# A change to a kernel

A Trainium2 kernel in raw Bass. Each change is traced through the code before it is run; then its result is given, and at the end why.

## The inputs

From the reference program:

~~~python
kernel_name = 'mk_adaln_d1_jaxref_r8_7e6d00'
_drawn_inputs = setup_inputs
def setup_inputs(seed: int=0):
    np.random.seed(seed)
    _w = jnp.asarray
    def _L0_attn_setup():
        import jax, jax.numpy as jnp
        import numpy as np
        B, S, D = (8, 256, 128)
        EPS = 1e-07
        def _loc_weights(steps):
            idx = jnp.arange(steps)
            location = jnp.abs(idx[None, :] - idx[:, None]).astype(jnp.float32)
            lw = 1.0 / (location + EPS) * (location != 0).astype(jnp.float32)
            return lw
        key = jax.random.key(seed)
        kx, kw = jax.random.split(key)
        x = jax.random.normal(kx, (B, S, D), dtype=jnp.float32)
        limit = float(np.sqrt(6.0 / (D + D)))
        W = jax.random.uniform(kw, (D, D), dtype=jnp.float32, minval=-limit, maxval=limit)
        b = jnp.zeros((D,), dtype=jnp.float32)
        return {'x': x, 'W': W, 'b': b}
    _L0_attn_in = _L0_attn_setup()
    def _L0_ffn_setup():
        import jax, jax.numpy as jnp
        import numpy as np
        D_MODEL, D_FF, N_EXPERTS, TOP_K = (128, 512, 8, 2)
        BATCH, SEQ = (2, 256)
        key = jax.random.key(seed)
        ks = jax.random.split(key, 10)
        s = 0.02
        return {'x': jax.random.normal(ks[0], (BATCH, SEQ, D_MODEL), jnp.float32), 'Wg': jax.random.normal(ks[1], (D_MODEL, N_EXPERTS), jnp.float32) * s, 'W1': jax.random.normal(ks[2], (N_EXPERTS, D_MODEL, D_FF), jnp.float32) * s, 'b1': jnp.zeros((N_EXPERTS, D_FF), jnp.float32), 'W2': jax.random.normal(ks[3], (N_EXPERTS, D_FF, D_MODEL), jnp.float32) * s, 'b2': jnp.zeros((N_EXPERTS, D_MODEL), jnp.float32), 'Ws1': jax.random.normal(ks[4], (D_MODEL, D_FF), jnp.float32) * s, 'bs1': jnp.zeros((D_FF,), jnp.float32), 'Ws2': jax.random.normal(ks[5], (D_FF, D_MODEL), jnp.float32) * s, 'bs2': jnp.zeros((D_MODEL,), jnp.float32)}
    _L0_ffn_in = _L0_ffn_setup()
    _L0_c = _w((lambda *s: np.random.randn(*s).astype(np.float32) * 0.05)(8, 128))
    _L0_wmod = _w((lambda *s: np.random.randn(*s).astype(np.float32) * 0.05)(128, 6 * 128) * 128 ** (-0.5))
    _d = {'L0_attn_x': _L0_attn_in['x'], 'L0_attn_W': _L0_attn_in['W'], 'L0_attn_b': _L0_attn_in['b'], 'L0_ffn_Wg': _L0_ffn_in['Wg'], 'L0_ffn_W1': _L0_ffn_in['W1'], 'L0_ffn_b1': _L0_ffn_in['b1'], 'L0_ffn_W2': _L0_ffn_in['W2'], 'L0_ffn_b2': _L0_ffn_in['b2'], 'L0_ffn_Ws1': _L0_ffn_in['Ws1'], 'L0_ffn_bs1': _L0_ffn_in['bs1'], 'L0_ffn_Ws2': _L0_ffn_in['Ws2'], 'L0_ffn_bs2': _L0_ffn_in['bs2'], 'L0_c': _L0_c, 'L0_wmod': _L0_wmod}
    _x0 = _d['L0_attn_x']
    _d['L0_attn_x'] = jax.random.normal(jax.random.fold_in(jax.random.key(seed), 1), (8, 1024, 128), dtype=_x0.dtype)
    del _x0
    return _d
def setup_inputs(seed=0):
    import zlib
    import numpy as np
    out = dict(_drawn_inputs(seed))
    spreads = {'L0_attn_b': (0.0, 0.8),
     'L0_ffn_b1': (0.0, 0.8),
     'L0_ffn_b2': (0.0, 0.462),
     'L0_ffn_bs1': (0.0, 0.8),
     'L0_ffn_bs2': (0.0, 0.336)}
    factors = {'L0_attn_W': 8.0,
     'L0_ffn_Wg': 2.872,
     'L0_ffn_W1': 5.207,
     'L0_ffn_W2': 4.073,
     'L0_ffn_Ws1': 3.706,
     'L0_ffn_Ws2': 2.849}
    for name, (base, spread) in spreads.items():
        noise = np.random.default_rng([zlib.crc32(name.encode()), seed]).standard_normal(out[name].shape)
        drawn = base * np.exp(spread * noise) if base else spread * noise
        out[name] = jnp.asarray(drawn.astype(out[name].dtype))
    for name, factor in factors.items():
        out[name] = (out[name] * factor).astype(out[name].dtype)
    return out
~~~

## The kernel

This version passes the check below. Parts that the changes do not touch are left out, as marked.

~~~python
from contextlib import ExitStack
import numpy as np
# ... lines 3 to 8 stand in the diff
ACT = mybir.ActivationFunctionType
AX = mybir.AxisListType
P = 128
B, S, D = 8, 1024, 128
G = S // P
T = B * S
E, F = 8, 512
C = F // P
TILE = 512
K = TILE // P
REGION = T + TILE
ROW = D + 2
ROW_TILES = 2 * T // TILE + E - 1
SPARE = E * REGION
X_ROWS = SPARE + TILE
Z_ROWS = 2 * T
NOWHERE = 2 * Z_ROWS
W2_AT, B1_AT, B2_AT = F, F + C * D, F + C * D + C
PACK = B2_AT + D
MOD = 6 * D
EPS_ATT = 1e-7
EPS_LN = 1e-5
SHARED_TILES = T // TILE
FRONT = 8
RING = 3
assert ROW_TILES % RING == 0
class Chain:
    def __init__(self, eng, sem, start):
        self.eng, self.sem, self.start, self.n = eng, sem, start, 0
    def __call__(self, ins, wait=True):
        ins.then_inc(self.sem, 1)
        self.n += 1
        if wait:
            self.eng.wait_ge(self.sem, self.now())
    def now(self):
        return self.start + self.n
def adaln_moe(nc, x, c_t, wmod, w_att, b_att, wg, packs, out):
    with ExitStack() as ctx:
        def sb(name, shape, dt=F32):
            return ctx.enter_context(nc.sbuf_tensor(name, shape, dt))
        def ps(name, shape):
            return ctx.enter_context(nc.psum_tensor(name, shape, F32))
        def sem(name):
            return ctx.enter_context(nc.semaphore(name))
        rows_x = nc.dram_tensor("rows_x", [X_ROWS, ROW], F32).ap()
        rows_z = nc.dram_tensor("rows_z", [Z_ROWS, D], F32).ap()
        ident = sb("ident", [P, P])
        offdiag = sb("offdiag", [P, P])
        before = sb("before", [P, P])
        ones = sb("ones", [P, P])
        lw = sb("lw", [P, (2 * G - 1) * P])
        minus_half = sb("minus_half", [P, B * G])
        expert_no = sb("expert_no", [P, G, E])
        token_no = sb("token_no", [P, G])
        region_at = sb("region_at", [P, E])
        tile_no = sb("tile_no", [P, ROW_TILES, E])
# ... lines 65 to 76 stand in the diff
        h2_t = sb("h2_t", [D, T])
        lw_mask = h2_t[:, 0:(2 * G - 1) * P]
# ... lines 79 to 85 left out
        xhat = sb("xhat", [P, G, D])
        xhat2 = sb("xhat2", [P, G, D])
        res_tmp = sb("res_tmp", [P, G, D])
        silu_b = res_tmp
        half_sign = xhat2
        h_ones = sb("h_ones", [P, 2, G, D + 1])
# ... lines 92 to 102 stand in the diff
        top_i = sb("top_i", [P, G, E], U32)
# ... lines 104 to 108 left out
        carry = sb("carry", [P, E])
# ... lines 110 to 115 stand in the diff
        w_first = sb("w_first", [P, G])
        w_second = sb("w_second", [P, G])
# ... lines 118 to 126 left out
        tile_u = sb("tile_u", [P, ROW_TILES])
        tile_r = sb("tile_r", [P, ROW_TILES])
# ... lines 129 to 136 stand in the diff
        value = ps("value", [P, 3, 512])
        misc = ps("misc", [P, 512])
        yacc = [value[:, 0, :], value[:, 1, :], misc[:, :]]
        xt_ps = value[:, 2, :]
# ... lines 141 to 145 left out
        shared_loaded = sem("shared_loaded")
        const_ready = sem("const_ready")
        const_step = sem("const_step")
        places_passed = sem("places_passed")
# ... lines 150 to 155 stand in the diff
        col_ready = sem("col_ready")
        mod_ps_ready = sem("mod_ps_ready")
        mod_evac = sem("mod_evac")
# ... lines 159 to 171 left out
        score_ready = sem("score_ready")
# ... lines 173 to 184 left out
        ln2_xhat = sem("ln2_xhat")
        ln2_mod_step = sem("ln2_mod_step")
        ln2_h = sem("ln2_h")
        second_rows = sem("second_rows")
        h2t_ps_ready = sem("h2t_ps_ready")
# ... lines 190 to 193 left out
        route_step = sem("route_step")
# ... lines 195 to 199 left out
        carried = sem("carried")
        slots_ready = sem("slots_ready")
        scattered = sem("scattered")
# ... lines 203 to 205 left out
        padded = sem("padded")
# ... lines 207 to 213 stand in the diff
        y_evac = sem("y_evac")
        y_step = sem("y_step")
        y_ready = sem("y_ready")
        y_sent = [sem(f"y_sent{i}") for i in range(RING)]
# ... lines 218 to 224 stand in the diff
        x_v = x.rearrange("(b p g) d -> p b (g d)", b=B, p=P, g=G)
        out_v = out.rearrange("(b p g) d -> b p (g d)", b=B, p=P, g=G)
# ... lines 227 to 233 stand in the diff
                eng.wait_ge(on, count)
        def exists(b):
            return not isinstance(b, int) or 0 <= b < B
# ... lines 237 to 244 left out
        def wait_alone(eng, *waits):
            for on, v in waits:
                if not isinstance(v, int) or v > 0:
                    eng.wait_ge(on, v)
                    eng.sem_inc(places_passed, 1)
        @block.sync
        def _(sp):
# ... lines 252 to 261 left out
            sp.dma_start(rows_x[SPARE:X_ROWS, :].rearrange("(p k) r -> p (k r)", p=P),
                         pad_rows[:, :, :].rearrange("p k r -> p (k r)")).then_inc(padded, 16)
# ... lines 264 to 270 stand in the diff
                             rows_x[bass.ds(r, TILE), :].rearrange("(p k) r -> p (k r)", p=P)).then_inc(x_loaded[par], 16)
                sp.dma_start(w_exp[par][:, :], packs[bass.ds(e, 1), :, :].rearrange("e p n -> (e p) n")).then_inc(w_loaded[par], 16)
# ... lines 273 to 297 left out
        def _(pool):
# ... lines 299 to 348 left out
            def gate_rows(b, par):
                pool.wait_ge(ln1_xhat, b + 1)
                wait(pool, value_step, G * (b - 1))
                h = h_ones[:, par, :, 0:D]
                scale = mod[:, bass.ds(b, 1), 1, :].to_broadcast([P, G, D])
                shift_ = mod[:, bass.ds(b, 1), 0, :].to_broadcast([P, G, D])
                nc.gpsimd.tensor_tensor(h, xhat[:, :, :], scale, ALU.mult).then_inc(gate_step, 1)
                pool.wait_ge(gate_step, b + 1)
                nc.gpsimd.tensor_tensor(h, h, shift_, ALU.add).then_inc(gated, 1)
# ... lines 358 to 362 left out
            def expert_rows(b):
                pool.wait_ge(ln2_xhat, b + 1)
                pool.wait_ge(h2t_ps_ready, 2 * b + 2)
                wait(pool, scattered, 16 * 2 * G * b)
                wait(pool, second_rows, b)
                scale = mod[:, bass.ds(b, 1), 4, :].to_broadcast([P, G, D])
                shift_ = mod[:, bass.ds(b, 1), 3, :].to_broadcast([P, G, D])
# ... lines 370 to 378 stand in the diff
                        nc.gpsimd.indirect_dma_start(rows_x[:, :], bass.IndirectOffsetOnAxis(ap=slot[:, k, g:g + 1], axis=0),
                                                     rows[:, g, :], None).then_inc(scattered, 16)
            def batch(b, par):
# ... lines 382 to 388 left out
                if exists(b - 1):
                    rstd_2(b - 1)
# ... lines 391 to 409 stand in the diff
                    send(RING * i + par, par)
# ... lines 411 to 430 stand in the diff
            act.dma_start(c_sb[:, :], c_t).then_inc(cond_loaded, 16)
            act.dma_start(wmod_sb[:, :], wmod).then_inc(cond_loaded, 16)
# ... lines 433 to 436 left out
            nc.scalar.activation(silu[:, :], c_sb[:, :], ACT.Exp, scale=-1.0).then_inc(silu_exp, 1)
            def modulation(n0, n1):
# ... lines 439 to 445 stand in the diff
                wait_alone(act, (gated, b))
                for g in range(G):
                    at = b * G + g
# ... lines 449 to 464 left out
# ... lines 465 to 475 stand in the diff
                nc.scalar.activation(h2_t[:, bass.ds(b * S, S)], h2_ts[:, :], ACT.Copy).then_inc(h2t_kept, 1)
# ... lines 477 to 479 left out
            def batch(b, par):
# ... lines 481 to 494 stand in the diff
                weights(b, 4)
                if exists(b + 1):
# ... lines 497 to 508 left out
                if exists(b - 1):
# ... lines 510 to 557 stand in the diff
            dve.wait_ge(distance_ready, 1)
            lw_chain(nc.vector.scalar_tensor_tensor(out=lw[:, :], in0=lw_mask[:, :], scalar=-1.0, in1=lw_mask[:, :], op0=ALU.mult, op1=ALU.max))
# ... lines 560 to 586 left out
            nc.vector.tensor_copy(mod_col[:, 0:2, :].rearrange("p m b -> p (m b)"), misc[:, 0:2 * B])
# ... lines 588 to 595 stand in the diff
            shift_1(1, 2)
            def normalise_2(b):
                dve.wait_ge(ln2_rstd, b + 1)
                wait(dve, ln2_h, b)
                for g in range(G):
                    ins = nc.vector.tensor_scalar(xhat2[:, g, :], res[:, bass.ds(b * G + g, 1), :].rearrange("p o d -> p (o d)"),
# ... lines 602 to 607 stand in the diff
                nc.vector.tensor_tensor(prob[:, t % 4, :].rearrange("p (h n) -> p h n", h=2), score[:, 2 * (t % 2):2 * (t % 2) + 2, :],
                                        lw[:, at:at + S].rearrange("p (h n) -> p h n", h=2), ALU.mult).then_inc(score_used, 1)
            def clear_diagonal(b, t):
                dve.wait_ge(exp_done, G * b + t + 1)
                own = prob[:, t % 4, t * P:(t + 1) * P]
                nc.vector.tensor_tensor(own, own, offdiag[:, :], ALU.mult).then_inc(prob_ready, 1)
# ... lines 614 to 627 left out
            def choose(b):
# ... lines 629 to 650 left out
                ins.then_inc(chosen_ready, 1)
                assert step.n == CHOOSE, step.n
            def take_ranks(b):
                dve.wait_ge(rank_ps_ready, b + 1)
# ... lines 655 to 661 stand in the diff
                step(nc.vector.tensor_tensor(hot_1[:, :, :], hot_1[:, :, :], place[:, :, :], ALU.mult), wait=False)
                step(nc.vector.tensor_tensor(hot_2[:, :, :], hot_2[:, :, :], place[:, :, :], ALU.mult))
                step(nc.vector.tensor_reduce(slot_f[:, 0, :], hot_1[:, :, :], AX.X, ALU.add), wait=False)
                step(nc.vector.tensor_reduce(slot_f[:, 1, :], hot_2[:, :, :], AX.X, ALU.add))
                dve.wait_ge(gap_exp, b + 1)
                step(nc.vector.tensor_scalar(gap_1[:, :], gap_e[:, :], 1.0, None, ALU.add))
                step(nc.vector.reciprocal(w_first[:, :], gap_1[:, :]))
# ... lines 669 to 681 stand in the diff
                if exists(b - 2):
# ... lines 683 to 707 left out
                for t in range(5, G):
                    weigh(b, t)
                    clear_diagonal(b, t - 1)
                    if isinstance(b, int) and b == 0 and t < G - 1:
# ... lines 712 to 720 stand in the diff
# ... lines 721 to 723 left out
            def shared(n):
                par, half = n % 2, n % 2
                dve.wait_ge(down_ready, n + 1)
                step = Chain(dve, y_step, 2 * n)
                bias = w_shared[:, B2_AT:PACK].rearrange("p (o d) -> p o d", o=1).to_broadcast([P, K, D])
                step(nc.vector.tensor_tensor(tile_y[par][:, :, :], yacc[par].rearrange("p (k d) -> p k d", k=K), bias, ALU.add))
                gate = mod[:, n // 2:n // 2 + 1, 5, :].to_broadcast([P, K, D])
# ... lines 731 to 742 stand in the diff
            step(nc.vector.tensor_tensor(count[:, :], misc[:, 0:E], region_at[:, :], ALU.subtract))
# ... lines 744 to 762 left out
# ... lines 763 to 802 stand in the diff
            pe.wait_ge(silu_ready, 1)
# ... lines 804 to 820 stand in the diff
# ... lines 821 to 824 left out
                misc_rows(xhat, half).then_inc(ht_ps_ready, 1)
# ... lines 826 to 839 left out
            def values(b, par, t):
# ... lines 841 to 844 left out
                for s in range(G):
                    c0 = (s % 3) * (D + 1)
# ... lines 847 to 857 stand in the diff
                    ins = nc.tensor.matmul(misc[:, g * E:(g + 1) * E], h2_ts[:, g * P:(g + 1) * P], wg_sb[:, :], start=True, stop=True)
                ins.then_inc(logits_ps_ready, 1)
            def ranks(b):
                pe.wait_ge(chosen_ready, b + 1)
                nc.tensor.matmul(misc[:, 0:E], before[:, :], earlier[:, G, :], start=True, stop=False)
                nc.tensor.matmul(misc[:, 0:E], ones[:, :], carry[:, :], start=False, stop=True).then_inc(rank_ps_ready, 1)
            def batch(b, par):
                scores(b, par, 0)
                if exists(b - 1):
# ... lines 867 to 880 stand in the diff
# ... lines 881 to 908 left out
# ... lines 909 to 919 stand in the diff
                for c in range(C):
                    pe.wait_ge(hidden_ready, C * n + c + 1)
# ... lines 922 to 925 left out
                ins.then_inc(down_ready, 1)
            pe.wait_ge(h2t_kept, FRONT // 2)
# ... lines 928 to 969 stand in the diff
                expert_up(j, i, par)
                if not last:
                    transpose_rows(j + 1, i + (par + 1) // RING, (par + 1) % RING)
                down(FRONT + j, w_exp[par], par)
# ... lines 974 to 979 left out
# ... lines 980 to 986 stand in the diff
# ... lines 987 to 1005 left out
~~~

## The check

Each version is built for the chip and then run in the instruction-level simulator with its race detector on. The run must end, and the outputs must be finite and agree with the reference within bounds. A version can fail by a data race, a semaphore race, a deadlock, NaN or inf, wrong values, a read of memory that it has not written, or a refusal by the build. The simulator fills memory that was never written with NaN and refuses most reads of bytes that still belong to an earlier tile.

## Change 1, to the kernel above

~~~diff
--- before.py
+++ after.py
@@ -3,6 +3,7 @@
 import concourse.bass as bass
 from concourse import mybir
 F32 = mybir.dt.float32
+F32R = mybir.dt.float32r
 I32 = mybir.dt.int32
 U32 = mybir.dt.uint32
 ALU = mybir.AluOpType
@@ -65,12 +66,12 @@
         pad_rows = sb("pad_rows", [P, K, ROW])
         c_sb = sb("c_sb", [P, B])
         silu = sb("silu", [P, B])
-        wmod_sb = sb("wmod_sb", [P, MOD])
         watt_sb = sb("watt_sb", [D, D])
         batt_sb = sb("batt_sb", [D, 1])
         wg_sb = sb("wg_sb", [D, E])
         w_shared = sb("w_shared", [P, PACK])
         w_exp = [sb(f"w_exp{i}", [P, PACK]) for i in range(RING)]
+        wmod_sb = w_exp[0][:, 0:MOD]
         mod = sb("mod", [P, B, 6, D])
         mod_col = sb("mod_col", [D, 4, B])
         res = sb("res", [P, B * G, D])
@@ -92,11 +93,14 @@
         work = sb("work", [P, RING * C * TILE])
         prob = work[:, 0:4 * S].rearrange("p (t s) -> p t s", t=4)
         h_t = [work[:, 4 * S:5 * S], work[:, 5 * S:6 * S]]
-        q_t = [sb(f"q_t{i}", [D, S]) for i in range(2)]
+        q_both = sb("q_both", [D, 2 * S])
+        q_t = [q_both[:, i * S:(i + 1) * S] for i in range(2)]
         den = sb("den", [P, G])
         rden = sb("rden", [P, G])
         row_1 = sb("row_1", [P, G, ROW])
         row_2 = sb("row_2", [P, G, ROW])
+        last_1 = work[:, 4 * S:4 * S + G * ROW].rearrange("p (g r) -> p g r", g=G)
+        last_2 = q_both[:, 0:G * ROW].rearrange("p (g r) -> p g r", g=G)
         h2_ts = sb("h2_ts", [D, S])
         logits = sb("logits", [P, G, E])
         top_v = sb("top_v", [P, G, E])
@@ -110,6 +114,7 @@
         place = sb("place", [P, G, E])
         slot_f = sb("slot_f", [P, 2, G])
         slot = sb("slot", [P, 2, G], I32)
+        last_slot = sb("last_slot", [P, 2, G], I32)
         gap = sb("gap", [P, G])
         gap_e = sb("gap_e", [P, G])
         gap_1 = sb("gap_1", [P, G])
@@ -129,8 +134,12 @@
         table_e = sb("table_e", [P, ROW_TILES], I32)
         table_r = sb("table_r", [P, ROW_TILES], I32)
         pad_at = sb("pad_at", [P, E], I32)
-        tile_x = [sb(f"tile_x{i}", [P, K, ROW]) for i in range(RING)]
-        tile_xt = res_tmp[:, 0:K, :].rearrange("p k d -> p (k d)")
+        tile_x = [lw[:, i * K * ROW:(i + 1) * K * ROW].rearrange("p (k r) -> p k r", k=K) for i in range(RING)]
+        tags = [sb(f"tags{i}", [P, K, 2]) for i in range(RING)]
+        xt_hi = sb("xt_hi", [D, TILE], F32R)
+        xt_lo = sb("xt_lo", [D, TILE], F32R)
+        w1_hi = sb("w1_hi", [D, F], F32R)
+        w1_lo = sb("w1_lo", [D, F], F32R)
         hidden = [work[:, i * C * TILE:(i + 1) * C * TILE].rearrange("p (c n) -> p c n", c=C) for i in range(RING)]
         tile_y = [sb(f"tile_y{i}", [P, K, D]) for i in range(RING)]
         score = ps("score", [P, 4, 512])
@@ -150,6 +159,7 @@
         distance_ready = sem("distance_ready")
         silu_step = sem("silu_step")
         lw_step = sem("lw_step")
+        last_step = sem("last_step")
         silu_exp = sem("silu_exp")
         silu_ready = sem("silu_ready")
         col_ps_ready = sem("col_ps_ready")
@@ -207,7 +217,11 @@
         x_loaded = [sem(f"x_loaded{i}") for i in range(RING)]
         w_loaded = [sem(f"w_loaded{i}") for i in range(RING)]
         xt_ps_ready = sem("xt_ps_ready")
-        xt_ready = sem("xt_ready")
+        x_hi_ready = sem("x_hi_ready")
+        x_split = sem("x_split")
+        w_hi_ready = sem("w_hi_ready")
+        w_split = sem("w_split")
+        tagged = sem("tagged")
         up_ready = sem("up_ready")
         hidden_ready = sem("hidden_ready")
         down_ready = sem("down_ready")
@@ -218,7 +232,7 @@
         z_loaded = [sem(f"z_loaded{i}") for i in range(2)]
         fin_step = sem("fin_step")
         fin_ready = sem("fin_ready")
-        front_loaded = sem("front_loaded")
+        front_loaded = [sem(f"front_loaded{i}") for i in range(2)]
         front_step = sem("front_step")
         front_stored = sem("front_stored")
         stored = sem("stored")
@@ -227,7 +241,8 @@
         z_v = rows_z.rearrange("(k b p g) d -> k b p (g d)", k=2, b=B, p=P, g=G)
         ROUTE, CHOOSE = 25, 13
         z_half = [[hidden[2][:, 2 * i + k, :] for k in range(2)] for i in range(2)]
-        z_front = [xhat[:, :, :], xhat2[:, :, :]]
+        z_front = [[xhat[:, :, :].rearrange("p g d -> p (g d)"), xhat2[:, :, :].rearrange("p g d -> p (g d)")],
+                   [r[:, :, :].rearrange("p g r -> p (g r)")[:, 0:G * D] for r in (row_1, row_2)]]
         block = ctx.enter_context(nc.Block())
         def wait(eng, on, count):
             if not isinstance(count, int) or count > 0:
@@ -264,7 +279,7 @@
             sp.wait_ge(padded, 16 * (E + 1))
             def load_tile(j, i, par, first):
                 if not first:
-                    wait_alone(sp, (y_sent[par], 16 * K * i), (y_evac, FRONT + j - RING + 1))
+                    wait_alone(sp, (tagged, j - RING + 1), (y_evac, FRONT + j - RING + 1))
                 e = sp.value_load(table_e[0:1, bass.ds(j, 1)], min_val=0, max_val=E - 1)
                 r = sp.value_load(table_r[0:1, bass.ds(j, 1)], min_val=0, max_val=SPARE)
                 sp.dma_start(tile_x[par][:, :, :].rearrange("p k r -> p (k r)"),
@@ -370,9 +385,9 @@
                 nc.gpsimd.tensor_tensor(xhat2[:, :, :], xhat2[:, :, :], scale, ALU.mult).then_inc(ln2_mod_step, 1)
                 pool.wait_ge(ln2_mod_step, b + 1)
                 nc.gpsimd.tensor_tensor(row_1[:, :, 0:D], xhat2[:, :, :], shift_, ALU.add).then_inc(ln2_h, 1)
-            def scatter(b):
+            def scatter(b, both_rows=(row_1, row_2), slot=slot):
                 wait_alone(pool, (slots_ready, b + 1))
-                for k, rows in enumerate((row_1, row_2)):
+                for k, rows in enumerate(both_rows):
                     if k == 1:
                         wait_alone(pool, (second_rows, b + 1))
                     for g in range(G):
@@ -391,19 +406,19 @@
                 if exists(b - 2):
                     scatter(b - 2)
             rstd_1(0, 1)
+            done = modulation(0, 1, 0)
+            gate_rows(0, 0)
             rstd_1(1, 2)
-            done = modulation(0, 2, 0)
-            gate_rows(0, 0)
+            done = modulation(1, 2, done)
             batches(pool, batch)
             expert_rows(B - 2)
             rstd_2(B - 1)
             scatter(B - 2)
-            expert_rows(B - 1)
-            scatter(B - 1)
+            scatter(B - 1, (last_1, last_2), last_slot)
             def send(j, par):
                 wait_alone(pool, (y_ready, j + 1))
                 for k in range(K):
-                    nc.gpsimd.indirect_dma_start(rows_z[:, :], bass.IndirectOffsetOnAxis(ap=tile_x[par][:, k, D:D + 1].bitcast(I32), axis=0),
+                    nc.gpsimd.indirect_dma_start(rows_z[:, :], bass.IndirectOffsetOnAxis(ap=tags[par][:, k, 0:1].bitcast(I32), axis=0),
                                                  tile_y[par][:, k, :], None, bounds_check=Z_ROWS - 1, oob_is_err=False).then_inc(y_sent[par], 16)
             with pool.Fori(0, ROW_TILES // RING) as i:
                 for par in range(RING):
@@ -411,20 +426,29 @@
             for par in range(RING):
                 pool.wait_ge(y_sent[par], 16 * K * (ROW_TILES // RING))
             pool.wait_ge(y_evac, FRONT)
-            with pool.Fori(0, FRONT // 2) as b:
+            def load_front(b, par):
                 for k in range(2):
-                    nc.gpsimd.dma_start(z_front[k].rearrange("p g d -> p (g d)"),
-                                        z_v[k, bass.ds(b, 1), :, :].rearrange("b p n -> (b p) n")).then_inc(front_loaded, 16)
-                pool.wait_ge(front_loaded, 32 * (b + 1))
+                    nc.gpsimd.dma_start(z_front[par][k], z_v[k, bass.ds(b, 1), :, :].rearrange("b p n -> (b p) n")).then_inc(front_loaded[par], 16)
+            def combine_front(b, i, par):
+                pool.wait_ge(front_loaded[par], 32 * (i + 1))
                 step = Chain(pool, front_step, 3 * b)
                 gate = mod[:, bass.ds(b, 1), 5, :].to_broadcast([P, G, D])
                 r = res[:, bass.ds(b * G, G), :]
-                step(nc.gpsimd.tensor_tensor(z_front[0], z_front[0], z_front[1], ALU.add))
-                step(nc.gpsimd.tensor_tensor(z_front[0], z_front[0], gate, ALU.mult))
-                step(nc.gpsimd.tensor_tensor(r, r, z_front[0], ALU.add), wait=False)
+                z0, z1 = (z.rearrange("p (g d) -> p g d", d=D) for z in z_front[par])
+                step(nc.gpsimd.tensor_tensor(z0, z0, z1, ALU.add))
+                step(nc.gpsimd.tensor_tensor(z0, z0, gate, ALU.mult))
+                step(nc.gpsimd.tensor_tensor(r, r, z0, ALU.add), wait=False)
                 wait_alone(pool, (front_step, step.now()))
                 nc.gpsimd.dma_start(out_v[bass.ds(b, 1), :, :].rearrange("b p n -> (b p) n"),
                                     r.rearrange("p g d -> p (g d)")).then_inc(front_stored, 16)
+            for b in range(2):
+                load_front(b, b)
+            with pool.Fori(0, FRONT // 4 - 1) as i:
+                for par in range(2):
+                    combine_front(2 * i + par, i, par)
+                    load_front(2 * i + par + 2, par)
+            for par in range(2):
+                combine_front(FRONT // 2 - 2 + par, FRONT // 4 - 1, par)
             pool.wait_ge(front_stored, 16 * (FRONT // 2))
         @block.scalar
         def _(act):
@@ -439,7 +463,7 @@
                 for n in range(n0, n1):
                     act.wait_ge(mod_ps_ready, n + 1)
                     nc.scalar.activation(mod[:, n // 2, 3 * (n % 2):3 * (n % 2) + 3, :].rearrange("p m d -> p (m d)"),
-                                         score[:, n % 4, 0:MOD // 2], ACT.Copy).then_inc(mod_evac, 1)
+                                         value[:, n % 3, 0:MOD // 2], ACT.Copy).then_inc(mod_evac, 1)
             def normalise(b):
                 act.wait_ge(ln1_ready, b + 1)
                 wait(act, ht_ps_ready, 2 * b)
@@ -465,11 +489,11 @@
             def second_copy(b):
                 act.wait_ge(ln2_h, b + 1)
                 nc.scalar.activation(row_2[:, :, 0:D], row_1[:, :, 0:D], ACT.Copy).then_inc(second_rows, 1)
-            def stage_h2t(b, half):
+            def stage_h2t(b, half, bank=misc[:, :]):
                 wait(act, logits_ps_ready, b)
                 wait(act, h2t_kept, b)
                 wait_alone(act, (h2t_ps_ready, 2 * b + half + 1))
-                nc.scalar.activation(h2_ts[:, half * 512:half * 512 + 512], misc[:, :], ACT.Identity,
+                nc.scalar.activation(h2_ts[:, half * 512:half * 512 + 512], bank, ACT.Identity,
                                      scale=mod_col[:, 3, bass.ds(b, 1)], bias=mod_col[:, 1, bass.ds(b, 1)]).then_inc(h2t_staged, 1)
             def keep_h2t(b):
                 wait_alone(act, (h2t_staged, 2 * b + 2))
@@ -481,14 +505,19 @@
                 weights(b, 0)
                 if isinstance(b, int) and b == 0:
                     normalise(1)
+                    modulation(4, 7)
                 if exists(b - 2):
                     gap_exponent(b - 2)
                 weights(b, 1)
                 if exists(b + 1):
                     transposed(b + 1, 1 - par, 0)
+                if isinstance(b, int) and b == 0:
+                    modulation(7, 10)
                 weights(b, 2)
                 if exists(b + 1):
                     transposed(b + 1, 1 - par, 1)
+                if isinstance(b, int) and b == 0:
+                    modulation(10, 2 * B)
                 weights(b, 3)
                 if exists(b + 1):
                     queries(b + 1, 1 - par, 0)
@@ -510,48 +539,76 @@
                     keep_h2t(b - 1)
                 if isinstance(b, int) and b == 0:
                     normalise(2)
-            modulation(0, 2)
+                    act.wait_ge(shared_loaded, 16)
+                    nc.scalar.activation(w1_hi[:, :], w_shared[:, 0:F], ACT.Copy).then_inc(w_hi_ready, 1)
             act.wait_ge(col_ready, 1)
             normalise(0)
-            modulation(2, 2 * B)
+            modulation(0, 4)
             for half in range(2):
                 transposed(0, 0, half)
             act.wait_ge(small_loaded, 48)
             for half in range(2):
                 queries(0, 0, half)
             batches(act, batch)
+            def split_x(n, src):
+                act.wait_ge(up_ready, C * n)
+                nc.scalar.activation(xt_hi[:, :], src, ACT.Copy).then_inc(x_hi_ready, 1)
+            def split_w(w):
+                nc.scalar.activation(w1_hi[:, :], w[:, 0:F], ACT.Copy).then_inc(w_hi_ready, 1)
             def relu(n, w, par):
                 for c in range(C):
                     act.wait_ge(up_ready, C * n + c + 1)
                     nc.scalar.activation(hidden[par][:, c, :], score[:, c, :], ACT.Relu,
                                          bias=w[:, B1_AT + c:B1_AT + c + 1]).then_inc(hidden_ready, 1)
+            def shared_rows(n):
+                return h2_t[:, n * TILE:(n + 1) * TILE]
+            nc.scalar.activation(xt_hi[:, :], shared_rows(0), ACT.Copy).then_inc(x_hi_ready, 1)
             gap_exponent(B - 2)
             act.wait_ge(value_step, G * B)
-            act.wait_ge(shared_loaded, 16)
             relu(0, w_shared, 0)
             second_copy(B - 2)
+            split_x(1, shared_rows(1))
             relu(1, w_shared, 1)
             stage_h2t(B - 1, 0)
+            stage_h2t(B - 1, 1, xt_ps)
+            split_x(2, shared_rows(2))
+            keep_h2t(B - 1)
             relu(2, w_shared, 0)
-            stage_h2t(B - 1, 1)
-            keep_h2t(B - 1)
-            relu(3, w_shared, 1)
             gap_exponent(B - 1)
-            for n in range(4, FRONT - 1):
+            for n in range(3, FRONT):
+                split_x(n, shared_rows(n))
                 relu(n, w_shared, n % 2)
-            second_copy(B - 1)
-            relu(FRONT - 1, w_shared, 1)
-            def expert(j, par):
+            def prepare(j, i, par):
+                act.wait_ge(w_loaded[par], 16 * (i + 1))
+                act.wait_ge(up_ready, C * (FRONT + j))
+                split_w(w_exp[par])
                 act.wait_ge(xt_ps_ready, j + 1)
-                act.wait_ge(up_ready, C * (FRONT + j))
-                nc.scalar.activation(tile_xt, xt_ps, ACT.Copy).then_inc(xt_ready, 1)
+                split_x(FRONT + j, xt_ps)
+            def expert(i, par, last=False):
+                j = RING * i + par
                 relu(FRONT + j, w_exp[par], par)
-            with act.Fori(0, ROW_TILES // RING) as i:
+                if not last:
+                    prepare(j + 1, i + (par + 1) // RING, (par + 1) % RING)
+            prepare(0, 0, 0)
+            with act.Fori(0, ROW_TILES // RING - 1) as i:
                 for par in range(RING):
-                    expert(RING * i + par, par)
-            with act.Fori(FRONT // 2, B) as b:
+                    expert(i, par)
+            for par in range(RING):
+                expert(ROW_TILES // RING - 1, par, last=(par == RING - 1))
+            def shared(b, half, last=False):
+                n = ROW_TILES + 2 * b + half
+                relu(n, w_shared, half)
+                if not last:
+                    wait_alone(act, (up_ready, C * (n + 1)))
+                    nc.scalar.activation(xt_hi[:, :], h2_t[:, bass.ds((2 * b + half + 1) * TILE, TILE)], ACT.Copy).then_inc(x_hi_ready, 1)
+            act.wait_ge(up_ready, C * (FRONT + ROW_TILES))
+            split_w(w_shared)
+            split_x(FRONT + ROW_TILES, shared_rows(FRONT))
+            with act.Fori(FRONT // 2, B - 1) as b:
                 for half in range(2):
-                    relu(ROW_TILES + 2 * b + half, w_shared, half)
+                    shared(b, half)
+            for half in range(2):
+                shared(B - 1, half, last=(half == 1))
         @block.vector
         def _(dve):
             lw_chain = Chain(dve, lw_step, 0)
@@ -588,8 +645,13 @@
             nc.vector.tensor_scalar(mod_col[:, 2:4, :].rearrange("p m b -> p (m b)"), misc[:, 2 * B:4 * B], 1.0, None, ALU.add).then_inc(col_ready, 1)
             shift_1(0, 1)
             lw_chain(nc.vector.tensor_scalar(lw[:, :], lw[:, :], EPS_ATT, None, ALU.add))
-            lw_chain(nc.vector.reciprocal(lw[:, :], lw[:, :]))
-            lw_chain(nc.vector.scalar_tensor_tensor(out=lw[:, :], in0=lw_mask[:, :], scalar=0.0, in1=lw[:, :], op0=ALU.not_equal, op1=ALU.mult))
+            def location_weights(t):
+                at = (G - 1 - t) * P
+                col = lw[:, at:(at + S if t == 0 else at + P)]
+                off = lw_mask[:, at:(at + S if t == 0 else at + P)]
+                lw_chain(nc.vector.reciprocal(col, col))
+                lw_chain(nc.vector.scalar_tensor_tensor(out=col, in0=off, scalar=0.0, in1=col, op0=ALU.not_equal, op1=ALU.mult))
+            location_weights(0)
             moments_1(1)
             dve.wait_ge(const_ready, 1)
             nc.vector.memset(den[:, :], 0.0)
@@ -602,6 +664,8 @@
                                                   moments2[:, g, 0:1], rstd2[:, g:g + 1], ALU.subtract, ALU.mult)
                 ins.then_inc(ln2_xhat, 1)
             def weigh(b, t):
+                if isinstance(b, int) and b == 0 and t > 0:
+                    location_weights(t)
                 dve.wait_ge(score_ready, G * b + t + 1)
                 wait(dve, value_step, G * b + t - 3)
                 at = (G - 1 - t) * P
@@ -655,7 +719,8 @@
                 rank = misc[:, 0:E].rearrange("p (o e) -> p o e", o=1).to_broadcast([P, G, E])
                 nc.vector.tensor_tensor(place[:, :, :], earlier[:, 0:G, :], rank, ALU.add).then_inc(rank_used, 1)
                 nc.vector.tensor_tensor(carry[:, :], carry[:, :], earlier[:, G, :], ALU.add).then_inc(carried, 1)
-            def assign(b):
+            def assign(b, both_rows=(row_1, row_2), slot=slot):
+                first_rows, other_rows = both_rows
                 step = Chain(dve, route_step, ROUTE * b + CHOOSE)
                 dve.wait_ge(rank_used, b + 1)
                 dve.wait_ge(carried, b + 1)
@@ -669,13 +734,19 @@
                 step(nc.vector.tensor_tensor(w_second[:, :], w_first[:, :], gap_e[:, :], ALU.mult))
                 dve.wait_ge(ln2_h, b + 1)
                 step(nc.vector.tensor_copy(slot[:, :, :], slot_f[:, :, :]), wait=False)
-                step(nc.vector.tensor_copy(row_1[:, :, D + 1], w_first[:, :]), wait=False)
-                step(nc.vector.tensor_copy(row_2[:, :, D + 1], w_second[:, :]), wait=False)
-                step(nc.vector.tensor_copy(row_1[:, :, D].bitcast(I32), token_no[:, :]), wait=False)
-                step(nc.vector.tensor_scalar(row_2[:, :, D].bitcast(I32), token_no[:, :], float(T), None, ALU.add))
+                step(nc.vector.tensor_copy(first_rows[:, :, D + 1], w_first[:, :]), wait=False)
+                step(nc.vector.tensor_copy(other_rows[:, :, D + 1], w_second[:, :]), wait=False)
+                step(nc.vector.tensor_copy(first_rows[:, :, D].bitcast(I32), token_no[:, :]), wait=False)
+                step(nc.vector.tensor_scalar(other_rows[:, :, D].bitcast(I32), token_no[:, :], float(T), None, ALU.add))
                 nc.vector.tensor_scalar(token_no[:, :], token_no[:, :], float(S), None, ALU.add).then_inc(slots_ready, 1)
                 dve.wait_ge(slots_ready, b + 1)
                 assert CHOOSE + step.n == ROUTE, step.n
+            def split_x(n, src):
+                dve.wait_ge(x_hi_ready, n + 1)
+                nc.vector.tensor_tensor(xt_lo[:, :], src, xt_hi[:, :].bitcast(F32), ALU.subtract).then_inc(x_split, 1)
+            def split_w(w, m):
+                dve.wait_ge(w_hi_ready, m + 1)
+                nc.vector.tensor_tensor(w1_lo[:, :], w[:, 0:F], w1_hi[:, :].bitcast(F32), ALU.subtract).then_inc(w_split, 1)
             ahead = moments_1
             def batch(b, par):
                 weigh(b, 0)
@@ -712,9 +783,26 @@
                         ahead(t + 1)
                 if isinstance(b, int) and b == 0:
                     shift_1(2, B)
+                    split_w(w_shared, 0)
+                if not exists(b + 1):
+                    clear_diagonal(b, G - 1)
+                    split_x(0, shared_rows(0))
                 if exists(b - 1):
                     choose(b - 1)
-                clear_diagonal(b, G - 1)
+                if exists(b + 1):
+                    clear_diagonal(b, G - 1)
+            def shared_rows(n):
+                return h2_t[:, n * TILE:(n + 1) * TILE]
+            def last_rows():
+                dve.wait_ge(ln2_xhat, B)
+                dve.wait_ge(h2t_ps_ready, 2 * B)
+                dve.wait_ge(score_ready, G * B)
+                step = Chain(dve, last_step, 0)
+                scale = mod[:, B - 1:B, 4, :].to_broadcast([P, G, D])
+                shift_ = mod[:, B - 1:B, 3, :].to_broadcast([P, G, D])
+                step(nc.vector.tensor_tensor(xhat2[:, :, :], xhat2[:, :, :], scale, ALU.mult))
+                nc.vector.tensor_tensor(last_1[:, :, 0:D], xhat2[:, :, :], shift_, ALU.add).then_inc(ln2_h, 1)
+                nc.vector.tensor_tensor(last_2[:, :, 0:D], xhat2[:, :, :], shift_, ALU.add).then_inc(second_rows, 1)
             batches(dve, batch)
             attend(B - 1)
             take_ranks(B - 2)
@@ -731,12 +819,17 @@
                 step(nc.vector.tensor_tensor(tile_y[par][:, :, :], tile_y[par][:, :, :], gate, ALU.mult))
                 r = res[:, (n // 2) * G + K * half:(n // 2) * G + K * half + K, :]
                 nc.vector.tensor_tensor(r, r, tile_y[par][:, :, :], ALU.add).then_inc(y_evac, 1)
+            split_x(1, shared_rows(1))
             shared(0)
+            last_rows()
+            split_x(2, shared_rows(2))
+            choose(B - 1)
             shared(1)
-            choose(B - 1)
+            split_x(3, shared_rows(3))
+            take_ranks(B - 1)
+            assign(B - 1, (last_1, last_2), last_slot)
             shared(2)
-            take_ranks(B - 1)
-            assign(B - 1)
+            split_x(4, shared_rows(4))
             shared(3)
             dve.wait_ge(total_ps_ready, 1)
             step = Chain(dve, table_step, 0)
@@ -763,40 +856,63 @@
             step(nc.vector.tensor_scalar(table_e[:, :], tile_e[:, :], float(E - 1), None, ALU.min))
             nc.vector.tensor_tensor(pad_at[:, :], count[:, :], region_at[:, :], ALU.add).then_inc(table_ready, 1)
             for n in range(4, FRONT):
+                if n + 1 < FRONT:
+                    split_x(n + 1, shared_rows(n + 1))
                 shared(n)
-            def expert(j, i, par, first=False):
-                dve.wait_ge(down_ready, FRONT + j + 1)
+            def prepare(j, par):
+                split_w(w_exp[par], 1 + j)
+                split_x(FRONT + j, xt_ps)
+            def expert(i, par, first=False, last=False):
+                j = RING * i + par
+                if not last:
+                    prepare(j + 1, (par + 1) % RING)
                 if not first:
                     dve.wait_ge(y_sent[par], 16 * K * i)
+                dve.wait_ge(down_ready, FRONT + j + 1)
                 bias = w_exp[par][:, B2_AT:PACK].rearrange("p (o d) -> p o d", o=1).to_broadcast([P, K, D])
+                nc.vector.tensor_copy(tags[par][:, :, :], tile_x[par][:, :, D:ROW]).then_inc(tagged, 1)
                 nc.vector.tensor_tensor(tile_y[par][:, :, :], yacc[par].rearrange("p (k d) -> p k d", k=K), bias, ALU.add).then_inc(y_evac, 1)
+                dve.wait_ge(tagged, j + 1)
                 dve.wait_ge(y_evac, FRONT + j + 1)
                 for k in range(K):
-                    ins = nc.vector.tensor_scalar(tile_y[par][:, k, :], tile_y[par][:, k, :], tile_x[par][:, k, D + 1:D + 2], None, ALU.mult)
+                    ins = nc.vector.tensor_scalar(tile_y[par][:, k, :], tile_y[par][:, k, :], tags[par][:, k, 1:2], None, ALU.mult)
                 ins.then_inc(y_ready, 1)
-            for j in range(RING):
-                expert(j, 0, j, True)
-            with dve.Fori(1, ROW_TILES // RING) as i:
+            prepare(0, 0)
+            for par in range(RING):
+                expert(0, par, first=True)
+            with dve.Fori(1, ROW_TILES // RING - 1) as i:
                 for par in range(RING):
-                    expert(RING * i + par, i, par)
+                    expert(i, par)
+            for par in range(RING):
+                expert(ROW_TILES // RING - 1, par, last=(par == RING - 1))
             for par in range(2):
                 dve.wait_ge(y_sent[par], 16 * K * (ROW_TILES // RING))
-            with dve.Fori(FRONT // 2, B) as b:
+            def shared_last(b, half, last=False):
+                n = ROW_TILES + 2 * b + half
+                if not last:
+                    dve.wait_ge(x_hi_ready, n + 2)
+                    nc.vector.tensor_tensor(xt_lo[:, :], h2_t[:, bass.ds((2 * b + half + 1) * TILE, TILE)],
+                                            xt_hi[:, :].bitcast(F32), ALU.subtract).then_inc(x_split, 1)
+                dve.wait_ge(down_ready, n + 1)
+                y = tile_y[half][:, :, :]
+                bias = w_shared[:, B2_AT:PACK].rearrange("p (o d) -> p o d", o=1).to_broadcast([P, K, D])
+                nc.vector.tensor_tensor(y, yacc[half].rearrange("p (k d) -> p k d", k=K), bias, ALU.add).then_inc(y_evac, 1)
+                dve.wait_ge(y_evac, n + 1)
+                dve.wait_ge(z_loaded[half], 32 * (b - FRONT // 2 + 1))
+                step = Chain(dve, fin_step, 3 * (2 * b + half - FRONT))
+                for k in range(2):
+                    step(nc.vector.tensor_tensor(y, y, z_half[half][k].rearrange("p (k d) -> p k d", k=K), ALU.add))
+                gate = mod[:, bass.ds(b, 1), 5, :].to_broadcast([P, K, D])
+                step(nc.vector.tensor_tensor(y, y, gate, ALU.mult))
+                r = res[:, bass.ds(b * G + K * half, K), :]
+                nc.vector.tensor_tensor(r, r, y, ALU.add).then_inc(fin_ready, 1)
+            split_w(w_shared, 1 + ROW_TILES)
+            split_x(FRONT + ROW_TILES, shared_rows(FRONT))
+            with dve.Fori(FRONT // 2, B - 1) as b:
                 for half in range(2):
-                    n = ROW_TILES + 2 * b + half
-                    dve.wait_ge(down_ready, n + 1)
-                    y = tile_y[half][:, :, :]
-                    bias = w_shared[:, B2_AT:PACK].rearrange("p (o d) -> p o d", o=1).to_broadcast([P, K, D])
-                    nc.vector.tensor_tensor(y, yacc[half].rearrange("p (k d) -> p k d", k=K), bias, ALU.add).then_inc(y_evac, 1)
-                    dve.wait_ge(y_evac, n + 1)
-                    dve.wait_ge(z_loaded[half], 32 * (b - FRONT // 2 + 1))
-                    step = Chain(dve, fin_step, 3 * (2 * b + half - FRONT))
-                    for k in range(2):
-                        step(nc.vector.tensor_tensor(y, y, z_half[half][k].rearrange("p (k d) -> p k d", k=K), ALU.add))
-                    gate = mod[:, bass.ds(b, 1), 5, :].to_broadcast([P, K, D])
-                    step(nc.vector.tensor_tensor(y, y, gate, ALU.mult))
-                    r = res[:, bass.ds(b * G + K * half, K), :]
-                    nc.vector.tensor_tensor(r, r, y, ALU.add).then_inc(fin_ready, 1)
+                    shared_last(b, half)
+            for half in range(2):
+                shared_last(B - 1, half, last=(half == 1))
         @block.tensor
         def _(pe):
             pe.wait_ge(cond_loaded, 32)
@@ -804,17 +920,19 @@
             for i, m in enumerate((0, 3, 1, 4)):
                 ins = nc.tensor.matmul(misc[:, i * B:(i + 1) * B], wmod_sb[:, m * D:(m + 1) * D], silu[:, :], start=True, stop=True)
             ins.then_inc(col_ps_ready, 1)
-            for n in range(2 * B):
-                if n >= 4:
-                    pe.wait_ge(mod_evac, n - 3)
-                half = (n % 2) * (MOD // 2)
-                nc.tensor.matmul(score[:, n % 4, 0:MOD // 2], silu_b[:, n // 2, :], wmod_sb[:, half:half + MOD // 2],
-                                 start=True, stop=True).then_inc(mod_ps_ready, 1)
+            def modulation(n0, n1):
+                for n in range(n0, n1):
+                    if n >= 3:
+                        pe.wait_ge(mod_evac, n - 2)
+                    half = (n % 2) * (MOD // 2)
+                    nc.tensor.matmul(value[:, n % 3, 0:MOD // 2], silu_b[:, n // 2, :], wmod_sb[:, half:half + MOD // 2],
+                                     start=True, stop=True).then_inc(mod_ps_ready, 1)
+            modulation(0, 4)
             pe.wait_ge(const_ready, 1)
             pe.wait_ge(col_ready, 1)
-            def misc_rows(src, half):
+            def misc_rows(src, half, bank=misc):
                 for k in range(4):
-                    ins = nc.tensor.transpose(misc[:, k * P:(k + 1) * P], src[:, 4 * half + k, :], ident[:, :])
+                    ins = nc.tensor.transpose(bank[:, k * P:(k + 1) * P], src[:, 4 * half + k, :], ident[:, :])
                 return ins
             def transpose_h(b, half):
                 pe.wait_ge(ln1_xhat, b + 1)
@@ -847,11 +965,11 @@
                     ins = nc.tensor.matmul(value[:, s // 3, c0:c0 + D + 1], prob[:, t % 4, s * P:(s + 1) * P], h_ones[:, par, t, :],
                                            start=(t == 0 and s % 3 == 0), stop=(t == G - 1), skip_group_check=True)
                 ins.then_inc(value_step, 1)
-            def transpose_h2(b, half):
+            def transpose_h2(b, half, bank=misc):
                 pe.wait_ge(ln2_xhat, b + 1)
-                if half:
+                if half and bank is misc:
                     pe.wait_ge(h2t_staged, 2 * b + 1)
-                misc_rows(xhat2, half).then_inc(h2t_ps_ready, 1)
+                misc_rows(xhat2, half, bank).then_inc(h2t_ps_ready, 1)
             def gate_logits(b):
                 pe.wait_ge(h2t_staged, 2 * b + 2)
                 for g in range(G):
@@ -867,14 +985,21 @@
                     values(b - 1, 1 - par, G - 2)
                 if exists(b - 2):
                     ranks(b - 2)
+                if isinstance(b, int) and b == 0:
+                    modulation(4, 7)
                 scores(b, par, 1)
                 if exists(b - 1):
                     values(b - 1, 1 - par, G - 1)
+                if isinstance(b, int) and b == 0:
+                    modulation(7, 10)
                 if exists(b + 1):
                     transpose_h(b + 1, 0)
                 scores(b, par, 2)
                 if exists(b + 1):
                     transpose_h(b + 1, 1)
+                if isinstance(b, int) and b == 0:
+                    modulation(10, 2 * B)
+                    pe.wait_ge(mod_evac, 2 * B)
                 scores(b, par, 3)
                 values(b, par, 0)
                 if exists(b + 1):
@@ -909,11 +1034,16 @@
             values(B - 1, 1, G - 2)
             values(B - 1, 1, G - 1)
             ranks(B - 2)
-            def up(n, w, src, first=False):
+            def up(n, m, first=False):
+                pe.wait_ge(w_split, m + 1)
+                pe.wait_ge(x_split, n + 1)
                 for c in range(C):
                     if not first:
                         pe.wait_ge(hidden_ready, C * (n - 1) + c + 1)
-                    nc.tensor.matmul(score[:, c, :], w[:, c * P:(c + 1) * P], src, start=True, stop=True).then_inc(up_ready, 1)
+                    at = slice(c * P, (c + 1) * P)
+                    nc.tensor.matmul(score[:, c, :], w1_lo[:, at], xt_hi[:, :], start=True, stop=False)
+                    nc.tensor.matmul(score[:, c, :], w1_hi[:, at], xt_lo[:, :], start=False, stop=False)
+                    nc.tensor.matmul(score[:, c, :], w1_hi[:, at], xt_hi[:, :], start=False, stop=True).then_inc(up_ready, 1)
             def down(n, w, par, first=False):
                 if not first:
                     pe.wait_ge(y_evac, n - 1)
@@ -928,42 +1058,38 @@
             pe.wait_ge(shared_loaded, 16)
             pe.wait_ge(score_used, G * B)
             def shared_up(n):
-                up(n, w_shared, h2_t[:, n * TILE:(n + 1) * TILE], first=(n == 0))
+                up(n, 0, first=(n == 0))
             def shared_down(n):
                 down(n, w_shared, n % 2, first=(n < 2))
             shared_up(0)
             pe.wait_ge(value_used, B)
             shared_down(0)
             shared_up(1)
-            shared_down(1)
             pe.wait_ge(rank_used, B - 1)
             transpose_h2(B - 1, 0)
+            transpose_h2(B - 1, 1, xt_ps)
+            shared_down(1)
+            gate_logits(B - 1)
             shared_up(2)
-            transpose_h2(B - 1, 1)
             shared_down(2)
-            gate_logits(B - 1)
+            ranks(B - 1)
             shared_up(3)
             shared_down(3)
-            ranks(B - 1)
-            shared_up(4)
-            pe.wait_ge(slots_ready, B)
+            pe.wait_ge(carried, B)
             nc.tensor.matmul(misc[:, 0:E], ones[:, :], carry[:, :], start=True, stop=True).then_inc(total_ps_ready, 1)
-            shared_down(4)
-            for n in range(5, FRONT):
+            for n in range(4, FRONT):
                 shared_up(n)
                 shared_down(n)
             pe.wait_ge(table_ready, 1)
             def transpose_rows(j, i, par, first=False):
                 pe.wait_ge(x_loaded[par], 16 * (i + 1))
                 if not first:
-                    pe.wait_ge(xt_ready, j)
+                    pe.wait_ge(x_split, FRONT + j)
                 for k in range(K):
                     ins = nc.tensor.transpose(xt_ps[:, k * P:(k + 1) * P], tile_x[par][:, k, 0:D], ident[:, :])
                 ins.then_inc(xt_ps_ready, 1)
             def expert_up(j, i, par):
-                pe.wait_ge(xt_ready, j + 1)
-                pe.wait_ge(w_loaded[par], 16 * (i + 1))
-                up(FRONT + j, w_exp[par], tile_xt)
+                up(FRONT + j, 1 + j)
             transpose_rows(0, 0, 0, True)
             def expert(i, par, last=False):
                 j = RING * i + par
@@ -980,7 +1106,7 @@
             with pe.Fori(FRONT // 2, B) as b:
                 for half in range(2):
                     n = ROW_TILES + 2 * b + half
-                    up(n, w_shared, h2_t[:, bass.ds((2 * b + half) * TILE, TILE)])
+                    up(n, 1 + ROW_TILES)
                     down(n, w_shared, half)
 def kernel(**inputs):
     from concourse import bacc
~~~

### Trace

1. Hunks in order.
- F32R is added.
- `wmod_sb` becomes columns 0:768 of `w_exp[0]`.
- `q_both` holds both `q_t`. `last_1` lies in `work`, `last_2` in `q_both`, and `last_slot` is new.
- `tile_x` moves into `lw`. `tags`, `xt_hi/lo` and `w1_hi/lo` are new.
- Semaphores change: `last_step`, `x_hi_ready`, `x_split`, `w_hi_ready`, `w_split`, `tagged`, and two `front_loaded`.
- `z_front` gets two pairs.
- SP waits on `tagged`.
- Pool: `scatter` takes its rows as arguments, modulation is split, `expert_rows(B - 1)` is removed, sends use `tags`, and the front combine is double buffered.
- ACT: modulation goes through `value`, spread over batch 0; hi copies are added.
- DVE: `location_weights` per column, `last_rows`, lo halves, tags.
- PE: modulation in `value`, three-matmul `up`, last h2 transposes in two banks, reordered front.

2. Shapes and space. PACK = 512+512+4+128 = 1156, which exceeds 768. `tile_x` needs 3·4·130 = 1560 of the 1920 columns in `lw`. `last_1` is work[4096:5136] of 6144, and `last_2` is 1040 of 2048. The new tensors add 8192+96+64 bytes; `wmod_sb` (3072) and `tile_x` (6240) go. The total shrinks.

3. Does modulation deadlock? PE `modulation(0, 4)`: n=3 waits `mod_evac` 1, which ACT gives after `normalise(0)`; nothing printed there needs later PE work. In batch 0, PE n=4..6 wait for 2..4, already given. ACT `modulation(4, 7)` follows `weights(0, 0)` and `normalise(1)`, whose `ht_ps_ready` 2 comes from the batch 0 transposes. PE n=7..9 wait for 5..7, met by that call. PE n=13..15 wait for 11..13, inside ACT's last call, which only needs `mod_ps_ready` 11 upward. PE `transpose_h(1, 1)` precedes its last group and ACT `transposed(1, 1, 1)` precedes ACT's. No cycle.

4. Does `value` collide with the attention values? `pe.wait_ge(mod_evac, 2 * B)` stands before `values(b, par, 0)`. Queries for b+1 run while values of b accumulate over all three banks, so they cannot live there. `silu_b` is `res_tmp`, now read until PE's batch 0. The writers of `res_tmp` are in omitted lines. `wmod_sb` is overwritten only by a load that needs `table_e`, far behind PE's reads.

5. `location_weights`: t=0 covers 896:1920, and t covers (7-t)·128 for 128 columns. `weigh` at t=1 reads 768:1792, all finished, with each step waited by `lw_chain`. The mask is `h2_t`; is it overwritten too soon? `keep_h2t(0)` follows `normalise_2(0)` on DVE in batch 1 through `h2t_staged`. It comes after all eight uses.

6. DVE `split_w(w_shared, 0)` precedes `clear_diagonal(0, 7)` and waits for ACT's end of batch 0. ACT there needs `normalise(2)`: `ht_ps_ready` 4, moments and shift (`shift_1(2, B)` is just before), and `gated` 2. `gate_rows(1)` asks for `value_step` 0, skipped. None needs the last diagonal. `shared_loaded` now gates batch 0; its issuing line is omitted.

7. End of DVE's last batch: `clear_diagonal(7, 7)` and then `split_x(0, ...)`, which waits for ACT past `batches`. ACT's `gap_exponent(B - 2)` comes after that copy, so the later `choose(B - 2)` closes no cycle.

8. The front, by order.
- PE up(0), down(0), up(1), which needs `x_split` 2. DVE gives it after `attend(B - 1)` and before `shared(0)`.
- PE then transposes both halves; half 1 goes to `xt_ps`, free since `value_used` B. `h2t_ps_ready` reaches 16 without ACT's staging between the halves.
- `last_rows` proceeds. ACT stages both after relu(1); down(1) needs relu(1), and `gate_logits` needs `h2t_staged` 16.
- DVE split_x(2) needs ACT's copy after staging and `up_ready` 8. `choose(7)` then feeds `ranks(7)`. down(2) needs `y_evac` 1.
- split_x(3) needs relu(2) and `gap_exponent(7)`, and up(2) already has its inputs. `take_ranks(7)` comes after PE's ranks. up(3) has `x_split` 4, so split_x(4) follows relu(3). No deadlock.

9. Is `second_rows` a semaphore race, since ACT makes 1..7 and DVE 8? ACT issues `second_copy(B - 2)` before `split_x(1, ...)`, and the Trainium skill's PSUM page calls the ScalarE queue strict FIFO. DVE waits `x_hi_ready` 2 before `last_rows`, so 8 follows 7. For `ln2_h`, DVE waited for 7 in `assign(B - 2)`. Both close.

10. `last_1` overlaps `h_t` and `last_2` overlaps `q_t`. `dve.wait_ge(score_ready, G * B)` covers the PE readers, as MATMULs complete in program order. Front hidden uses work[0:4096] only. The first write of `hidden[2]` is expert 2, behind loaded rows; SP's wait on `scattered` is in omitted lines. `xhat2` is overwritten after `h2t_ps_ready` 16. PE rewrites misc for totals after `carried` 8, which DVE issues after the read of rank.

11. Three-matmul `up`: start on the lo·hi product only, all in one bank, with no other group in it. The last one increments `up_ready`. Writers of F32R tensors are ACT copies and DVE subtractions, and the subtraction has at most one PSUM input. hi+lo keeps the missing bits. ACT reads `xt_ps`, then `x_hi_ready` releases DVE, so the bank is not shared at once. Overwrites: xt_hi after `up_ready` C·n; `xt_lo` after x_hi_ready n+1; w1 after C·(FRONT+j). DVE's older reads precede those ups through `x_split` and `w_split`.

12. Expert ring, ROW_TILES=39. j=0: prepare, up, transposes of tile 1 (`x_split` 9), down. Middle j=10: SP load waits `tagged` 8 and `y_evac` 16, both from tile 7, the former user of slot 1. DVE prepare(11) needs relu(10) and transposes(11), which precede down(10). down(10) wants `y_evac` 17, from tile 8, done. Last j=38: no prepare. `tags` are overwritten after `y_sent[par]` 64·i, and `tagged` is waited before the scaling.

13. Tail counts. w_split m = 40 waits for 41 = 1+39+1. x n = 47 waits for 48. The first tail n is 39+8 = 47. The last, n = 54, has no successor copy. ACT's read of h2_t for batch 7 is behind relus that PE waited on, so its write is complete.

14. Pool front combine: b=0,1 loaded, one loop trip combining 0,1 and loading 2,3, then 2,3 with counts 64. Each reload follows `front_step` of the reader. `row_1` and `row_2` are free once every expert row was sent.

15. Weighing: no printed line gives a fault. The riskiest new access is the `last_1`/`last_2` write with its `second_rows` increment, closed by `score_ready` G·B and by `x_hi_ready` 2 behind `second_copy(B - 2)`. The remaining doubt is omitted lines: users of `res_tmp` and the issue point of the shared weights. The forecast is a pass.

Verdict before the run: it passes the check (chance of passing: 79 in 100).

### Result

The version passed the check.

## Why change 1 passed

A near version failed with a data race:

~~~text
RaceCondition: Single-core race (core 0)
WRITE(slot) without proper synchronization with prior op READ(slot) that updates scattered to 1552, but this WRITE only waited on scattered >= 1536.
Prior Instruction I-969 :  PL DMACopy out=[dt.float32@rows_x_set:[[130, 70144], [1, 130]]] in=[dt.float32@row_1_set:[[1040, 128], [1, 130]], dt.int32@slot_set:[[16, 128], [1, 1]], R[Pool_last_index_967]] queue=qPoolDynamic mode=Copy oob_is_err=True cce_op=AluOpType.bypass single_packet=False ant_dge_precooked=False  update:S[scattered]+=16
[cut]
~~~

From that version to this one:

~~~diff
--- before.py
+++ after.py
@@ -115,4 +115,5 @@
         slot_f = sb("slot_f", [P, 2, G])
         slot = sb("slot", [P, 2, G], I32)
+        last_slot = sb("last_slot", [P, 2, G], I32)
         gap = sb("gap", [P, G])
         gap_e = sb("gap_e", [P, G])
@@ -385,5 +386,5 @@
                 pool.wait_ge(ln2_mod_step, b + 1)
                 nc.gpsimd.tensor_tensor(row_1[:, :, 0:D], xhat2[:, :, :], shift_, ALU.add).then_inc(ln2_h, 1)
-            def scatter(b, both_rows=(row_1, row_2)):
+            def scatter(b, both_rows=(row_1, row_2), slot=slot):
                 wait_alone(pool, (slots_ready, b + 1))
                 for k, rows in enumerate(both_rows):
@@ -414,5 +415,5 @@
             rstd_2(B - 1)
             scatter(B - 2)
-            scatter(B - 1, (last_1, last_2))
+            scatter(B - 1, (last_1, last_2), last_slot)
             def send(j, par):
                 wait_alone(pool, (y_ready, j + 1))
@@ -566,4 +567,5 @@
             act.wait_ge(value_step, G * B)
             relu(0, w_shared, 0)
+            second_copy(B - 2)
             split_x(1, shared_rows(1))
             relu(1, w_shared, 1)
@@ -718,5 +720,5 @@
                 nc.vector.tensor_tensor(place[:, :, :], earlier[:, 0:G, :], rank, ALU.add).then_inc(rank_used, 1)
                 nc.vector.tensor_tensor(carry[:, :], carry[:, :], earlier[:, G, :], ALU.add).then_inc(carried, 1)
-            def assign(b, both_rows=(row_1, row_2)):
+            def assign(b, both_rows=(row_1, row_2), slot=slot):
                 first_rows, other_rows = both_rows
                 step = Chain(dve, route_step, ROUTE * b + CHOOSE)
@@ -826,5 +828,5 @@
             split_x(3, shared_rows(3))
             take_ranks(B - 1)
-            assign(B - 1, (last_1, last_2))
+            assign(B - 1, (last_1, last_2), last_slot)
             shared(2)
             split_x(4, shared_rows(4))
~~~

The easiest break is the last batch's slot table. In the earlier kernel Pool's `expert_rows(B - 1)` ran `wait(pool, scattered, 16 * 2 * G * b)`, 256·7 = 1792, before giving `ln2_h`. `assign` waits `ln2_h` before `step(nc.vector.tensor_copy(slot[:, :, :], slot_f[:, :, :]), wait=False)`. So the old indices had been read first.

The change moves that work to DVE's `last_rows()`, which waits for `ln2_xhat`, `h2t_ps_ready` and `score_ready`, never for `scattered`. Its `ln2_h` therefore no longer means that `scatter(B - 2)` is finished.

The near version still wrote the shared `slot`. Scatters 0 to 5 end at 1536. I-969, reading `row_1` and `slot`, raises `scattered` to 1552, so it is the first DMA of `scatter(6)`, and the write had waited only for 1536. The message shows it for this pair: the write needs proper synchronization, here a wait, that covers the prior read. The DMA page of the Trainium skill likewise makes the full completion increment the ordering.

Here `last_slot` is passed to both `assign(B - 1, ...)` and `scatter(B - 1, ...)`. With `last_1` and `last_2` replacing the rows, batch 7 touches none of the bytes those DMAs read. The versions also differ by ACT's `second_copy(B - 2)`, which neither touches `slot` nor raises `scattered`. By the printed calls, `second_rows` would without it end one short of the 8 that `scatter(B - 1)` waits for. That is a separate fault, which the message does not report. The near version was not run on a chip; there the indices could change under the DMA.

The trace in hindsight. The forecast was right. The trace missed the decisive risk. Step 2 only counts the bytes of `last_slot`, and no step asks what orders the last slot write against `scatter(6)`. Step 15 names the `last_1`/`last_2` write as riskiest, closed by `score_ready` and `x_hi_ready`; neither covers the slot read. Step 10 comes nearest, but among the buffers of the last batch's rows it covers the old readers of `h_t` and `q_t` and never those of `slot`. Steps 4 and 10 lean on left-out lines for `res_tmp` and SP's `scattered` wait, step 9 on the unseen call of `assign(B - 2)`. The pass settles in the simulator the doubts about `res_tmp` and the shared weights' load.

To carry over. When a change moves a producer to another engine, list every wait the old producer made before its increment, and check each buffer whose reuse relied on that increment, small index tables read by in-flight DMAs included.
